# A change to a kernel

A Trainium2 kernel in raw Bass. Each change is traced through the code before it is run; then its result is given, and at the end why.

## The inputs

From the reference program:

~~~python
kernel_name = 'mk_perceiver_d1_seqx_r2_a6c956'
~~~

The reference program's inputs, by name, type and shape:

~~~text
x: float32 [8, 64, 512]
ctx_1024: float32 [8, 1601, 512]
L0_xattn_Wq: float32 [512, 512]
L0_xattn_bq: float32 [512]
L0_xattn_Wk: float32 [512, 512]
L0_xattn_bk: float32 [512]
L0_xattn_Wv: float32 [512, 512]
L0_xattn_bv: float32 [512]
L0_xattn_ln_gamma: float32 [512]
L0_xattn_ln_beta: float32 [512]
L0_attn_q_weight: float32 [512, 16, 32]
L0_attn_v_weight: float32 [512, 16, 32]
L0_attn_out_w: float32 [512, 512]
L0_attn_out_b: float32 [512]
L0_ffn_w_q: float32 [512, 512]
L0_ffn_w_k: float32 [512, 512]
L0_ffn_w_gate: float32 [512, 64]
L0_ffn_value_experts: float32 [8, 8, 512, 64]
L0_ffn_output_experts: float32 [8, 8, 64, 512]
~~~

## The kernel

This version passes the check below. Parts that the changes do not touch are left out, as marked.

~~~python
from contextlib import ExitStack
from math import sqrt
import concourse.bass as bass
from concourse import mybir
F32 = mybir.dt.float32
F32R = mybir.dt.float32r
BF16 = mybir.dt.bfloat16
ALU = mybir.AluOpType
ACT = mybir.ActivationFunctionType
AX_X = mybir.AxisListType.X
P = 128
MASKED = -1e30
LN_EPS = 1e-5
def perceiver_block(nc, a, out):
    B, S, D = a["x"].shape
    T = a["ctx_1024"].shape[1]
    N = B * S
    KC = D // P
    NT = N // P
    ROWS = 4
    CH = T // (P * ROWS)
    REM = T - CH * P * ROWS
    NSLOT = CH * ROWS + 1
    H1 = 16
    D1 = D // H1
    H2 = 8
    D2 = D // H2
    NE = 8
    NG = S // 16
    HALF = REM - 1
    INV1 = 1.0 / sqrt(D1)
# ... lines 32 to 37 stand in the diff
            return ctx.enter_context(nc.sbuf_tensor(name, shape, dt))
        def sem(name):
            return ctx.enter_context(nc.semaphore(name))
        raw = sb("raw", [P, NSLOT, D])
        hi = sb("hi", [P, NSLOT, D], F32R)
        lo = sb("lo", [P, NSLOT, D], F32R)
        xres = sb("xres", [P, NT, D])
# ... lines 45 to 48 left out
        wk = sb("wk", [P, KC, D])
# ... lines 50 to 56 left out
        psum_tmp = sb("psum_tmp", [P, D])
# ... lines 58 to 71 left out
        which = sb("which", [P, 32])
# ... lines 73 to 92 left out
        left, right, srow = raw[:, 12, :], raw[:, 11, :], raw[:, 10, :]
        row_terms = psum_tmp[:, :].rearrange("p (c j g q) -> p c j g q", c=KC, j=4, q=8)
        wv_again = raw[:, 4:8, :]
        wv_raw = sx[:, 4:8, :]
        z = sx[:, 0:4, :]
        tmp = raw[:, 9:11, :]
        wg_raw = raw[:, 8, :].rearrange("p (k n) -> p k n", n=P)
        wg_hi = hi[:, 8, :].rearrange("p (k n) -> p k n", n=P)
        wg_lo = lo[:, 8, :].rearrange("p (k n) -> p k n", n=P)
# ... lines 102 to 106 left out
        gate_rep = [wk, g32]
        o_buf = [mb, qT]
        gm_rows = nc.dram_tensor("gm_rows", [H2 * NE, N], F32).ap()
        ering = sxf[:, 2112:2112 + 2 * D].rearrange("p (r n) -> p r n", r=2)
        gateT = sxf[:, 3136:3136 + N]
        gsc = raw[:, 11, :].rearrange("p (r n) -> p r n", r=2)
        gates = gsc[:, 0, :]
        gsel = gsc[:, 1, :]
        gm = sxf[:, 3648:3648 + NT * H2 * NE]
        tie = sb("tie", [P, NT * H2 * NE])
        gmax = sb("gmax", [P, NT * H2])
        ps = ctx.enter_context(nc.psum_tensor("ps", [P, 8, 512], F32))
        acc, mir = ps[:, 0:3, :], ps[:, 3:6, :]
        bank = [ps[:, n, :] for n in range(8)]
        ld_x, ld_qv, ld_wq, ld_wv, ld_wk, ld_par, ld_beta = (sem(s) for s in ("ld_x", "ld_qv", "ld_wq", "ld_wv", "ld_wk", "ld_par", "ld_beta"))
        ld_ctx = [sem(f"ld_ctx{c}") for c in range(CH + 1)]
        ld_first, ld_second = sem("ld_first"), sem("ld_second")
        first_hi, first_lo = sem("first_hi"), sem("first_lo")
        ld_bk, ld_bv, ld_wv2, ld_wg = (sem(s) for s in ("ld_bk", "ld_bv", "ld_wv2", "ld_wg"))
        ld_w = [sem("ld_w0"), sem("ld_w1")]
        consts, bfconst, blank_set = sem("consts"), sem("bfconst"), sem("blank_set")
        c_mm, c_done, ld_bq = sem("c_mm"), sem("c_done"), sem("ld_bq")
        s_stats, s_aggr, s_var, s_rstd, s_norm = (
            [sem(f"{s}{n}") for n in range(4)] for s in ("s_stats", "s_aggr", "s_var", "s_rstd", "s_norm"))
        xT_mm, xT_hi, xT_lo = sem("xT_mm"), sem("xT_hi"), sem("xT_lo")
        w_hi, w_lo, wq_low = sem("w_hi"), sem("w_lo"), sem("wq_low")
        q_mm, q_done = sem("q_mm"), sem("q_done")
        ctx_hi, ctx_lo, ctx_sum, sum_out = (sem(s) for s in ("ctx_hi", "ctx_lo", "ctx_sum", "sum_out"))
        gram_mm, cr_act, ld_tail, g_tail, mir_mm, g_add, gt_mm, gh_done, gl_done = (
            sem(s) for s in ("gram_mm", "cr_act", "ld_tail", "g_tail", "mir_mm", "g_add", "gt_mm", "gh_done", "gl_done"))
        flip_done, turn_done, upflip_done, lower_done = (sem(s) for s in ("flip_done", "turn_done", "upflip_done", "lower_done"))
        m_mm, m_done, kv_mm, kv_done = (sem(s) for s in ("m_mm", "m_done", "kv_mm", "kv_done"))
        half_ones, s_mm, srow_done, sT_mm, s_done, r_mm, pick_done = (
            sem(s) for s in ("half_ones", "s_mm", "srow_done", "sT_mm", "s_done", "r_mm", "pick_done"))
        bk_near, rk_near, rv_sum, right_near, rb_done, r2_mm, r2_dve, r2_act = (
            sem(s) for s in ("bk_near", "rk_near", "rv_sum", "right_near", "rb_done", "r2_mm", "r2_dve", "r2_act"))
        att_mm, y_done, xb_done, z_done, x1_done, ob_done = (
            sem(s) for s in ("att_mm", "y_done", "xb_done", "z_done", "x1_done", "ob_done"))
        qq_done, vv_mm, vv_done, samepos_done = (sem(s) for s in ("qq_done", "vv_mm", "vv_done", "samepos_done"))
        d_mm, d_add, d_exp, sqb_mm, row_done, d_rec, nv_mm, nv_done, vv_ones = (
            sem(s) for s in ("d_mm", "d_add", "d_exp", "sqb_mm", "row_done", "d_rec", "nv_mm", "nv_done", "vv_ones"))
        lg_mm, mx_done, nm_done, e_done, eT_mm, eT_done = (
            sem(s) for s in ("lg_mm", "mx_done", "nm_done", "e_done", "eT_mm", "eT_done"))
        pT_mm, pT_hi, pT_lo, op_mm, x2_done = (sem(s) for s in ("pT_mm", "pT_hi", "pT_lo", "op_mm", "x2_done"))
        k_done, wg_hi_done, wg_lo_done, gl_mm, gT_done, gl2_mm, ge_done, g_step, gm_done = (
            sem(s) for s in ("k_done", "wg_hi_done", "wg_lo_done", "gl_mm", "gT_done", "gl2_mm", "ge_done", "g_step", "gm_done"))
        gmT_mm, gmT_done, gm_stored = (sem(s) for s in ("gmT_mm", "gmT_done", "gm_stored"))
        ld_rep = [sem("ld_rep0"), sem("ld_rep1")]
        v_zero, v_mm, v_gated, v_added = (sem(s) for s in ("v_zero", "v_mm", "v_gated", "v_added"))
        e_rec, e_scaled, num_mm, oT_done = (sem(s) for s in ("e_rec", "e_scaled", "num_mm", "oT_done"))
        o_mul, o_hi, o_lo, out_mm, fin, st_out = (sem(s) for s in ("o_mul", "o_hi", "o_lo", "out_mm", "fin", "st_out"))
# ... lines 158 to 160 left out
        def blocks(w):
            return w.rearrange("(k p) n -> p k n", p=P)
# ... lines 163 to 167 left out
            return slice(i * P, (i + 1) * P)
        def by_batch(t):
            return t.rearrange("p k (b q) -> p k b q", q=S)
        def vq_bank():
            return bank[7][:, 2 * P:3 * P]
        def num_tile(i):
            pair_of_banks = ps[:, 2 * (i // 2):2 * (i // 2) + 2, 2 * P * (i % 2):2 * P * (i % 2) + 2 * P]
            return pair_of_banks.rearrange("p b (k q) -> p k b q", q=S)
        def chunk(c):
# ... lines 177 to 182 stand in the diff
            return t[:, 15 * P:16 * P]
        def low_pairs(rows):
            return g32f[rows, P:16 * P].rearrange("p (m n) -> p m n", m=3)[:, :, 2 * P:4 * P].rearrange("p m (s n) -> p m s n", n=P)
        def quarters(n):
            return slice(D1 * (n // 4), D1 * (n // 4) + D1), slice(D1 * (n % 4), D1 * (n % 4) + D1)
        def lower(t):
            return t[:, P:16 * P].rearrange("p (m n) -> p m n", m=3)[:, :, 2 * P:4 * P]
# ... lines 190 to 210 left out
        def right_of(b):
            return raw[:, 4 + b, :] if b < B - 1 else psum_tmp[:, :]
# ... lines 213 to 217 left out
        def near4(rows):
            return hm4[rows, :].unsqueeze(1).unsqueeze(3).broadcast_to([rows.stop - rows.start, KC, 4, D1])
# ... lines 220 to 237 left out
            return bank[(7, 6, 4, 5)[i]]
        def three(pe, dst, wh, wl, xh, xl, first, last):
            pe.matmul(dst, wh, xh, start=first, stop=False)
            pe.matmul(dst, wh, xl, start=False, stop=False)
            return pe.matmul(dst, wl, xh, start=False, stop=last)
        @block.sync
        def _(sp):
# ... lines 245 to 251 stand in the diff
                        sp.dma_start(raw[rows, chunk(c), :], src).then_inc(ld_ctx[c], 16)
            def load_tail(b):
                sp.dma_start(tail_row, a["ctx_1024"][b, T - 1:T, :].broadcast_to([P, D])).then_inc(ld_tail, 16)
                sp.dma_start(tail_col[:, :], a["ctx_1024"][b, T - 1, :].rearrange("(k p) -> p k", p=P),
                             allow_slow_non_contiguous=True).then_inc(ld_tail, 16)
            def next_tail(b):
                sp.wait_ge(sum_out, b)
                sp.wait_ge(g_add, b * 6 - 5)
                load_tail(b)
            for t, n, landed in ((0, 1, ld_first), (1, 1, ld_second), (2, 2, ld_ctx[0])):
                sp.dma_start(raw[:, t:t + n, :], a["ctx_1024"][0, 0:P * ROWS, :].rearrange("(p r) d -> p r d", r=ROWS)[:, t:t + n, :]
                             ).then_inc(landed, 16)
            load_ctx(0, 1)
            sp.dma_start(xres[:, :, :], a["x"].rearrange("b s d -> (b s) d").rearrange("(i p) d -> p i d", p=P)).then_inc(ld_x, 16)
            load_ctx(0, 2)
# ... lines 267 to 284 stand in the diff
                next_tail(b)
            sp.wait_ge(ctx_lo, 4 * B)
            sp.wait_ge(ctx_sum, NADD * B)
            sp.dma_start(wv_again, blocks(a["WvT"])).then_inc(ld_wv2, 16)
            sp.dma_start(left[0:64, :], a["bk"].rearrange("(o d) -> o d", o=1).broadcast_to([64, D])).then_inc(ld_bk, 16)
            sp.dma_start(right, a["bv"].rearrange("(o d) -> o d", o=1).broadcast_to([P, D])).then_inc(ld_bv, 16)
            sp.dma_start(raw[:, half(0), :], blocks(a["qw"])).then_inc(ld_w[0], 16)
# ... lines 292 to 296 left out
            sp.dma_start(wv_raw, blocks(a["qw"])).then_inc(ld_qv, 16)
            sp.wait_ge(r2_mm, 2)
            sp.dma_start(raw[:, half(1), :], blocks(a["owT"])).then_inc(ld_w[1], 16)
            sp.wait_ge(gl_done, B + 2)
            sp.dma_start(g32[:, :, :], blocks(a["vw"])).then_inc(ld_qv, 16)
            sp.wait_ge(w_lo, 3)
            sp.dma_start(raw[:, half(0), :], blocks(a["wq2"])).then_inc(ld_w[0], 16)
            sp.wait_ge(wg_hi_done, 1)
            sp.dma_start(wg_raw[:, :, 0:H2 * NE], blocks(a["wg"])).then_inc(ld_wg, 16)
            sp.wait_ge(w_lo, 4)
            sp.wait_ge(nv_mm, KC)
            sp.dma_start(raw[:, half(1), :], blocks(a["wk2"])).then_inc(ld_w[1], 16)
            def load_expert(name, e, before):
                sp.wait_ge(w_lo, before)
                sp.dma_start(raw[:, half(e % 2), :], blocks(a[name][e])).then_inc(ld_w[e % 2], 16)
            def load_gates(e):
                rows = gm_rows.rearrange("(k hh e) n -> hh e k n", hh=2, e=NE)
                for hh in range(2):
                    sp.dma_start(gate_rep[e % 2][hh * D2:(hh + 1) * D2, :, :],
                                 rows[hh, e].unsqueeze(0).broadcast_to([D2, KC, N])).then_inc(ld_rep[e % 2], 16)
# ... lines 317 to 337 left out
        def _(pool):
# ... lines 339 to 355 left out
            hm = headmask[:, :].rearrange("p (h d) -> p h d", d=D1)
            pool.affine_select(out=hm, in_=hm, compare_op=ALU.is_ge, fill=0.0, base=0,
                               pattern=[[-D1, 4], [0, D1]], channel_multiplier=1).then_inc(consts, 1)
            pool.wait_ge(consts, 10 + NE)
            pool.affine_select(out=hm, in_=hm, compare_op=ALU.is_ge, fill=0.0, base=D1 - 1,
                               pattern=[[D1, 4], [0, D1]], channel_multiplier=-1).then_inc(consts, 1)
# ... lines 362 to 386 stand in the diff
                    if n:
                        pool.wait_ge(bfconst, n)
                    pool.affine_select(out=cz, in_=cz, compare_op=ALU.is_ge, fill=fill, base=base,
# ... lines 390 to 398 stand in the diff
            pool.wait_ge(sum_out, B)
            for i in range(NT):
                pool.tensor_tensor(xres[:, i, :], xres[:, i, :], beta[:, :], ALU.add).then_inc(xb_done, 1)
            for i in range(3):
                rstd_of(1, i)
                rstd_of(2, i)
# ... lines 405 to 427 left out
            with pool.Fori(0, NE) as e:
                add_values(e)
        @block.scalar
        def _(act):
            def xT_high(n, ks=range(KC)):
                for k in ks:
                    act.wait_ge(xT_mm, KC * (n + n // 2) + k + 1)
                    act.activation(gh[:, k, :], bank[xT_bank(n, k)][:, :], ACT.Copy).then_inc(xT_hi, 1)
            def ctx_high(b, c, first):
                r = chunk(c)
                act.wait_ge(ld_ctx[c], b * landed(c) + landed(c))
                if not first:
# ... lines 440 to 446 stand in the diff
                else:
                    act.wait_ge(ld_ctx[c], 16)
                r = ROWS * c + t
                act.activation(hi[:, r, :], raw[:, r, :], ACT.Copy).then_inc(first_hi if t < ROWS - 1 else ctx_hi, 1)
            def last_cross_rows():
                act.wait_ge(gram_mm, B * 4)
                for m in range(3):
                    act.activation(cross[:, m, :], bank[3 + m][:, :], ACT.Copy).then_inc(cr_act, 1)
                act.wait_ge(s_mm, 1)
                act.activation(srow, bank[7][:, :], ACT.Copy).then_inc(srow_done, 1)
            def turn(b, ns):
                if ns.start == 0:
                    act.wait_ge(flip_done, b * 7 + 7)
                for n in ns:
                    src, dst = quarters(n)
# ... lines 462 to 475 stand in the diff
                else:
                    act.wait_ge(m_mm, b * 4)
                    act.wait_ge(gl_done, b)
                act.wait_ge(g_add, b * 6 + 6)
                act.wait_ge(lower_done, b + 1)
                act.activation(gh[:, :, :], g32[:, :, :], ACT.Copy).then_inc(gh_done, 1)
            def m_copy(b, ms=range(KC)):
                for m in ms:
                    act.wait_ge(m_mm, b * 4 + m + 1)
                    act.activation(mb[:, m, :], bank[6 + m % 2][:, :], ACT.Copy).then_inc(m_done, 1)
            for c in range(3):
                for t in range(ROWS):
                    first_high(c, t)
            ctx_high(0, 3, True)
            act.wait_ge(ld_wq, 16)
# ... lines 491 to 507 stand in the diff
                turn(b, range(0, 5))
                m_copy(b - 1, (0,))
# ... lines 510 to 519 stand in the diff
                gh_high(b)
            turn_between_copies(1)
            rest_of(1)
            with act.Fori(2, B - 1) as b:
                ctx_high(b + 1, 0, False)
                turn_between_copies(b)
                rest_of(b)
            last_cross_rows()
            def w_high(n, slot, count):
                act.wait_ge(ld_w[slot], 16 * count)
                act.activation(hi[:, half(slot), :], raw[:, half(slot), :], ACT.Copy).then_inc(w_hi, 1)
            m_copy(B - 2, (0,))
            act.wait_ge(sT_mm, 1)
            act.activation(scol[:, :, :].rearrange("p k (b r) -> p k b r", r=4),
                           bank[7][:, :].rearrange("p (k b r) -> p k b r", k=KC, b=B)[:, :, :, 0:4], ACT.Copy).then_inc(s_done, 1)
            m_copy(B - 2, (1,))
            w_high(W_Q1, 0, 1)
            m_copy(B - 2, (2,))
            def right_part(b):
                act.wait_ge(right_near, 1)
                act.activation(right_of(b), right, ACT.Copy, scale=batch_of[:, b:b + 1]).then_inc(rb_done, 1)
            def last_gh_high():
# ... lines 542 to 544 left out
                act.activation(upper(ghf, 5 * P), upper(g32f, 5 * P), ACT.Copy).then_inc(gh_done, 1)
                act.activation(last_block(ghf), last_block(g32f), ACT.Copy).then_inc(gh_done, 1)
                act.wait_ge(gt_mm, 1)
                act.activation(lower(ghf), mir[:, 0:2, :].rearrange("p m n -> p (m n)")[:, 0:6 * P].rearrange("p (m n) -> p m n", m=3),
                               ACT.Copy).then_inc(gh_done, 1)
            def group_spread(n):
                act.wait_ge(r2_mm, n + 1)
                src = group_bank(n).rearrange("p (m d) -> p m d", d=D1)
                dst = kv[:, groups[n][0]:groups[n][1], :].rearrange("p b (c j d) -> p (b c) j d", j=4, d=D1)
                for j in range(4):
                    act.activation(dst[:, :, j, :], src, ACT.Copy, scale=headmask[:, D1 * j:D1 * j + 1]).then_inc(r2_act, 1)
            for b in range(4):
                right_part(b)
            m_copy(B - 2, (3,))
# ... lines 559 to 561 left out
            act.activation(kv[:, B - 2, 0:P], bank[6][:, 0:P], ACT.Copy).then_inc(kv_done, 1)
            for b in range(4, 7):
                right_part(b)
            m_copy(B - 1, (0,))
            group_spread(2)
            right_part(B - 1)
            m_copy(B - 1, (1,))
            w_high(W_OUT, 1, 1)
            m_copy(B - 1, (2, 3))
            def xT_pair_high(n, h):
                for k in range(KC):
                    act.wait_ge(xT_mm, pair_base(n, h) + k + 1)
                    act.activation(gh[:, k, pair(h)], bank[xT_bank(n, k)][:, pair(h)], ACT.Copy).then_inc(xT_hi, 1)
            xT_pair_high(1, 0)
            xT_pair_high(1, 1)
            for k in range(KC):
                act.wait_ge(q_mm, KC + k + 1)
                act.activation(grouped(qT[:, k, :]), natural(q1_bank(k)[:, :]), ACT.Copy).then_inc(q_done, 1)
# ... lines 580 to 583 left out
            def values_out(g):
                act.wait_ge(vv_mm, g + 1)
                act.activation(vv[:, g, :, 0:D1], vv_bank(g)[:, :].rearrange("p (h d) -> p h d", d=D1), ACT.Copy,
                               scale=INV1).then_inc(vv_done, 1)
            def near_high(c):
                act.wait_ge(pT_mm, c + 1)
                act.activation(natural(wvh[:, c, :]), grouped(turn_bank(c)[:, :]), ACT.Copy).then_inc(pT_hi, 1)
# ... lines 591 to 601 left out
            act.activation(wg_hi, wg_raw, ACT.Copy).then_inc(wg_hi_done, 1)
# ... lines 603 to 617 left out
            for k in range(KC):
                act.wait_ge(q_mm, 2 * KC + k + 1)
                act.activation(qT[:, k, :], q2_bank(k)[:, :], ACT.Copy, scale=SCALE2).then_inc(q_done, 1)
            w_high(W_VE, 0, 3)
            act.wait_ge(gl_mm, 1)
            act.activation(gateT[0:H2 * NE, :], bank[0][0:H2 * NE, :], ACT.Copy).then_inc(gT_done, 1)
# ... lines 624 to 627 left out
            def expert_high(w, used):
                act.wait_ge(ld_w[w % 2], 16 * (3 + w // 2))
                act.wait_ge(used[0], used[1])
                act.activation(hi[:, half(w % 2), :], raw[:, half(w % 2), :], ACT.Copy).then_inc(w_hi, 1)
            for e in range(NE):
# ... lines 633 to 636 left out
                if e == 0:
                    act.wait_ge(gmT_mm, 1)
                    act.activation(gmT, bank[2][0:H2 * NE, :], ACT.Copy).then_inc(gmT_done, 1)
            def o_high(e, i):
                act.wait_ge(o_mul, NT * e + i + 1)
                act.activation((wvh, gh)[e][:, :, of_tile(i)], o_buf[e][:, :, of_tile(i)], ACT.Copy).then_inc(o_hi, 1)
# ... lines 643 to 649 left out
            for e in range(2, NE):
                expert_high(NE + e, (out_mm, e - 1))
                act.wait_ge(o_mul, parts(e))
                act.activation((wvh, gh)[e % 2][:, :, :], o_buf[e % 2][:, :, :], ACT.Copy).then_inc(o_hi, 1)
        @block.tensor
        def _(pe):
# ... lines 656 to 698 left out
            def gram(b, first, between=None):
                for c in range(CH + 1):
                    r = chunk(c)
                    if not first or c == CH:
                        pe.wait_ge(ctx_lo, b * 4 + c + 1)
                    for t in range(r.start, r.stop):
                        if first and c < CH:
                            if t == 0:
                                pe.wait_ge(first_hi, 1)
                            elif t < r.stop - 1:
                                pe.wait_ge(first_lo, (ROWS - 1) * c + t - r.start + 1)
# ... lines 710 to 716 stand in the diff
                        if start and not first:
                            pe.wait_ge(g_add, b * 6 - 3)
                        block = [slice(m * P, (m + 1) * P) for m in range(KC)]
                        hb = hi[:, t, :].rearrange("p (j n) -> p j n", n=P)
                        lb = lo[:, t, :].rearrange("p (j n) -> p j n", n=P)
                        high = ((block[0], acc[:, 0, 0:3 * P], hb[:, 0:3, :], True, False), (block[1], acc[:, 1, 0:3 * P], hb[:, 1:4, :], True, False),
                                (block[2], acc[:, 2, 0:2 * P], hb[:, 2:4, :], True, True), (block[3], acc[:, 2, 2 * P:4 * P], hb[:, 0:4:3, :], False, True))
                        def high_product(m):
                            cols, dst, x, opens, closes = high[m]
                            if t < CH * ROWS:
                                pe.matmul(dst, hi[:, t, cols], x, start=start and opens, stop=t == CH * ROWS - 1 and closes,
                                          skip_group_check=True)
                        if first and start:
# ... lines 730 to 732 left out
                        w = hi[:, t, block[0]]
                        if not (first and start):
# ... lines 735 to 737 left out
                        w = hi[:, t, block[1]]
                        if not (first and start):
# ... lines 740 to 742 left out
                        w = hi[:, t, block[2]]
                        if not (first and start):
                            high_product(2)
                        pe.matmul(mir[:, 0, :], w, lb, start=start, stop=stop, skip_group_check=True)
                        w = hi[:, t, block[3]]
                        if not (first and start):
# ... lines 749 to 751 left out
            def last_mirror():
# ... lines 753 to 756 left out
                for m, row in enumerate(((blk(c01, 0), blk(c01, 2), blk(c2, 0)),
                                         (blk(c01, 3), blk(c2, 1), blk(c3, 1)),
                                         (blk(c2, 2), blk(c3, 2), blk(c01, 1), blk(c3, 3)))):
                    for n, src in enumerate(row):
                        mm = pe.transpose(mir[:, m, n * P:(n + 1) * P], src, ident[:, :])
                mm.then_inc(mir_mm, 1)
            def last_g_transposes():
                pe.wait_ge(g_add, B * 6)
                for n, (row, col) in enumerate(((3, 0), (0, 1), (0, 2), (1, 2), (1, 3), (2, 3))):
                    mm = pe.transpose(mir[:, n // 4, (n % 4) * P:(n % 4 + 1) * P], g32[:, row, col * P:(col + 1) * P], ident[:, :])
                mm.then_inc(gt_mm, 1)
            def m_part(b, m, first):
# ... lines 769 to 775 stand in the diff
                    pe.wait_ge(kv_done, b)
                if not (first and m < 2):
                    pe.wait_ge(m_done, b * 4 + m - 1)
                for k in range(KC):
                    rows = slice(m * P, (m + 1) * P)
                    mm = three(pe, bank[6 + m % 2][:, :], gh[:, k, rows], gl[:, k, rows], wvh[:, k, :], wvl[:, k, :],
                               k == 0, k == KC - 1)
                mm.then_inc(m_mm, 1)
            def kv_part(b, cs=range(KC)):
                if cs.start == 0:
                    pe.wait_ge(m_done, b * 4 + 4)
                for c in cs:
                    for k in range(KC):
                        for j in range(4):
                            cols = slice(c * P + D1 * j, c * P + D1 * j + D1)
                            mm = pe.matmul(head_block(bank[6], c, j), wk[:, k, cols], mb[:, k, cols],
                                           start=(k == 0), stop=(k == KC - 1))
                if cs.stop == KC:
                    mm.then_inc(kv_mm, 1)
            def last_kv_part():
                b = B - 1
                for k in range(KC):
# ... lines 798 to 800 left out
                    for c in range(KC):
                        for j in range(4):
                            cols = slice(c * P + D1 * j, c * P + D1 * j + D1)
                            pe.matmul(head_block(bank[6], c, j), wk[:, k, cols], mb[:, k, cols],
# ... lines 805 to 811 left out
            def products_of(b, first):
                for m in range(KC):
                    m_part(b, m, first)
            def run_in():
                pe.wait_ge(blank_set, 1)
                for _ in range(9):
                    pe.matmul(bank[7][:, :], blank[:, 0:P], blank[:, :], start=True, stop=True)
            run_in()
            gram(0, True)
# ... lines 821 to 832 stand in the diff
                pe.wait_ge(m_done, 4 * (B - 2))
                for odd in range(2):
                    for j in range(4):
                        mm = pe.matmul(bank[7][32 * j:32 * j + 32, :], halves[:, 16 - 16 * odd:48 - 16 * odd], sx[:, 2 * j + odd, :],
                                       start=(odd == 0), stop=(odd == 1))
                mm.then_inc(s_mm, 1)
# ... lines 839 to 843 left out
            def sum_rows():
# ... lines 845 to 847 left out
                for step in range(2):
                    for n in range(2):
                        k = 2 * n + step
                        pe.matmul(bank[0][64 + 32 * n:96 + 32 * n, :], scol[:, k, :], wk[:, k, :], start=(step == 0), stop=(step == 1))
                        mm = pe.matmul(bank[0][32 * n:32 * n + 32, :], scol[:, k, :], wv_again[:, k, :], start=(step == 0), stop=(step == 1))
                mm.then_inc(r_mm, 1)
            def group_corrections(n):
                first, end = groups[n]
# ... lines 856 to 861 left out
                pe.matmul(group_bank(n), ident[:, :], kv[:, first:end, 0:P], start=True, stop=False, skip_group_check=True)
                pe.wait_ge(rb_done, end)
                at = group_bank(n).rearrange("p (b m) -> p b m", m=P)
                for c in range(KC):
                    for j in range(4):
                        cols = slice(c * P + D1 * j, c * P + D1 * j + D1)
                        mm = pe.matmul(at[D1 * j:D1 * j + D1, :, D1 * c:D1 * c + D1], left[:, cols], raw[:, 4 + first:4 + end, cols],
                                       start=False, stop=True, skip_group_check=True)
                mm.then_inc(r2_mm, 1)
            def attend(i):
# ... lines 872 to 879 left out
                elif i < NT - 1:
# ... lines 881 to 902 left out
            kv_part(B - 2)
# ... lines 904 to 923 left out
            def project_1(n, cs):
                for c in cs:
                    if n == 0:
                        pe.wait_ge(y_done, (3, 2, 0, 4)[c])
                    for k in range(KC):
# ... lines 929 to 931 left out
                        mm = three(pe, q1_bank(c)[:, pair(n)], hi[:, k, cols], lo[:, k, cols], gh[:, k, pair(n)], gl[:, k, pair(n)],
# ... lines 933 to 1036 left out
            def out_part(i, ks):
                for k in ks:
                    pe.wait_ge(pT_lo, k + 1)
                    rows = slice(i * P, (i + 1) * P)
                    mm = three(pe, out_bank(i)[:, :], wvh[:, k, rows], wvl[:, k, rows], hi[:, 4 + k, :], lo[:, 4 + k, :],
# ... lines 1042 to 1062 left out
            def queries(c, h):
                if h == 0:
                    pe.wait_ge(x2_done, c + 1)
                for k in range(KC):
# ... lines 1067 to 1069 left out
                    mm = three(pe, q2_bank(c)[:, pair(h)], hi[:, k, cols], lo[:, k, cols], gh[:, k, pair(h)], gl[:, k, pair(h)],
# ... lines 1071 to 1073 left out
            def keys(c):
                for k in range(KC):
                    cols = slice(c * P, (c + 1) * P)
                    mm = three(pe, bank[2 + c][:, :], hi[:, 4 + k, cols], lo[:, 4 + k, cols], gh[:, k, :], gl[:, k, :],
# ... lines 1078 to 1124 left out
            def value_block(e, i):
                if e:
                    pe.wait_ge(v_gated, e * NT + i - 3)
                for k in range(KC):
                    rows = slice(i * P, (i + 1) * P)
                    mm = three(pe, bank[4 + i][:, :], gh[:, k, rows], gl[:, k, rows], hi[:, 4 * (e % 2) + k, :],
                               lo[:, 4 * (e % 2) + k, :], k == 0, k == KC - 1)
# ... lines 1132 to 1161 left out
            def output_products(e):
                pe.wait_ge(w_lo, e + (7 + NE))
                bh, bl = ((wvh, wvl), (gh, gl))[e % 2]
                for i in range(NT):
# ... lines 1166 to 1172 left out
                    elif i == 0:
                        pe.wait_ge(o_lo, parts(e))
                    for k in range(KC):
                        rows = slice(i * P, (i + 1) * P)
                        mm = three(pe, bank[4 + i][:, :], bh[:, k, rows], bl[:, k, rows], hi[:, 4 * (e % 2) + k, :],
                                   lo[:, 4 * (e % 2) + k, :], e == 0 and k == 0, e == NE - 1 and k == KC - 1)
# ... lines 1179 to 1185 left out
        def _(dve):
            def norm_front(n, i):
                src = xn if n == 1 else xres
                dve.bn_stats(stats[:, i, :], src[:, i, :]).then_inc(s_stats[n], 1)
# ... lines 1190 to 1193 left out
            def norm_back(n, i):
                src = xn if n == 1 else xres
                dve.wait_ge(s_rstd[n], i + 1)
                dve.tensor_scalar(xn[:, i, :], src[:, i, :], mv[:, i, 0:1], rstd[:, i:i + 1],
                                  ALU.subtract, ALU.mult).then_inc(s_norm[n], 1)
            def xT_low(n, ks=range(KC)):
                for k in ks:
                    dve.wait_ge(xT_hi, KC * (n + n // 2) + k + 1)
                    dve.tensor_tensor(gl[:, k, :], bank[xT_bank(n, k)][:, :], gh[:, k, :].bitcast(F32), ALU.subtract).then_inc(xT_lo, 1)
            def query_copy(k):
                dve.wait_ge(q_mm, k + 1)
                dve.tensor_scalar(qT[:, k, :], bank[6 + k % 2][:, :], bq[:, k:k + 1], INV1, ALU.add, ALU.mult).then_inc(q_done, 1)
            def ctx_low(b, c):
# ... lines 1207 to 1213 stand in the diff
                dve.wait_ge(gram_mm, b * 4 + 4)
                dve.wait_ge(ld_tail, b * 32 + 32)
                if not first:
                    dve.wait_ge(gl_done, b)
                    dve.wait_ge(lower_done, b)
                for m, cols in enumerate((slice(0, 3), slice(1, 4), slice(2, 4), slice(0, 4, 3))):
                    n = 3 if m < 2 else 2
# ... lines 1221 to 1224 left out
            def straight_sums(b):
                dve.wait_ge(g_tail, b * 4 + 4)
                if isinstance(b, int) and b == B - 1:
# ... lines 1228 to 1241 left out
            def flip_low(b):
                dve.wait_ge(gram_mm, b * 4 + 4)
                if not isinstance(b, int) or b > 0:
                    dve.wait_ge(lower_done, b)
                row2, row3, rows01 = by_block(mir[:, 0, :]), by_block(mir[:, 1, :]), by_block(mir[:, 2, :])
                for dst, src in ((flipped[:, 0:2, :], rows01[:, 0:4:2, :]), (flipped[:, 2, :], rows01[:, 3, :]), (flipped[:, 8, :], rows01[:, 1, :]),
                                 (flipped[:, 3:5, :], row2[:, 1:3, :]), (flipped[:, 6, :], row2[:, 0, :]),
                                 (flipped[:, 5, :], row3[:, 2, :]), (flipped[:, 7:10:2, :], row3[:, 1:4:2, :])):
                    dve.transpose(dst, src).then_inc(flip_done, 1)
            def turned_sums(b):
                dve.wait_ge(g_add, b * 6 + 3)
                dve.wait_ge(turn_done, b + 1)
                g = upper(g32f, 5 * P)[:, :, 0:2 * P]
                dve.tensor_tensor(g, g, kv[:, 0:3, P:3 * P], ALU.add).then_inc(g_add, 1)
                g = g32f[:, 2 * P:12 * P].rearrange("p (m n) -> p m n", m=2)[:, :, 0:P]
                dve.tensor_tensor(g, g, by_block(kv[:, 3, P:3 * P]), ALU.add).then_inc(g_add, 1)
                g = by_block(g32[:, 3, :])[:, 0:4:3, :]
                dve.tensor_tensor(g, g, by_block(kv[:, 4, P:3 * P]), ALU.add).then_inc(g_add, 1)
            def flip_up(b):
                dve.wait_ge(g_add, b * 6 + 6)
                t = upflip.rearrange("p m s n -> p (m s) n")
                g = by_block(g32f)
                for dst, src in ((t[:, 1:3, :], g[:, 1:3, :]), (t[:, 3:5, :], g[:, 6:8, :]), (t[:, 5, :], g[:, 11, :]), (t[:, 0, :], g[:, 12, :])):
                    dve.transpose(dst, src).then_inc(upflip_done, 1)
            def gl_low(b):
                dve.wait_ge(gh_done, b + 1)
                dve.tensor_tensor(gl[:, :, :], g32[:, :, :], gh[:, :, :].bitcast(F32), ALU.subtract).then_inc(gl_done, 1)
# ... lines 1269 to 1274 left out
            def sum_copy(b):
                dve.wait_ge(ctx_sum, b * NADD + NADD)
                dve.wait_ge(ld_tail, b * 32 + 32)
                dve.scalar_tensor_tensor(out=sx[:, b, :], in0=tail_row, scalar=ident[:, 0:1], in1=psum_tmp[:, :],
                                         op0=ALU.mult, op1=ALU.add).then_inc(sum_out, 1)
            def first_low(c, t):
                if t < ROWS - 1:
                    dve.wait_ge(first_hi, (ROWS - 1) * c + t + 1)
                else:
                    dve.wait_ge(ctx_hi, c + 1)
                r = ROWS * c + t
                dve.tensor_tensor(lo[:, r, :], raw[:, r, :], hi[:, r, :].bitcast(F32), ALU.subtract
                                  ).then_inc(first_lo if t < ROWS - 1 else ctx_lo, 1)
            dve.memset(blank[:, :], 0.0).then_inc(blank_set, 1)
            for c in range(2):
                for t in range(ROWS):
# ... lines 1291 to 1300 left out
            ctx_low(0, 3)
            xT_low(0, (0, 1))
            def wq_part(ks, done):
                dve.tensor_tensor(wvl[:, ks, :], mb[:, ks, :], wvh[:, ks, :].bitcast(F32), ALU.subtract).then_inc(done, 1)
            dve.wait_ge(w_hi, 1)
            wq_part(slice(0, 3), wq_low)
            xT_low(0, (2, 3))
            wq_part(slice(3, 4), w_lo)
# ... lines 1309 to 1325 stand in the diff
            ctx_low(1, 3)
            gl_low(0)
            ctx_low(2, 0)
            dve.tensor_reduce(samepos[:, :], ident[:, :].rearrange("p (m q) -> p q m", q=8), AX_X, ALU.add).then_inc(samepos_done, 1)
            dve.wait_ge(samepos_done, 1)
            dve.tensor_scalar(apart[:, :], samepos[:, :], 1.0, -MASKED, ALU.subtract, ALU.mult).then_inc(samepos_done, 1)
# ... lines 1332 to 1335 left out
            def sums_of(b):
# ... lines 1337 to 1340 left out
                turned_sums(b)
                flip_up(b)
                ctx_low(b + 1, 1)
                kv_keep(b - 1)
                ctx_low(b + 1, 2)
                ctx_low(b + 1, 3)
                gl_low(b)
            sums_of(1)
            with dve.Fori(2, B - 1) as b:
                ctx_low(b + 1, 0)
                sums_of(b)
            def w_low(n, slot):
                dve.wait_ge(w_hi, n + 3)
                dve.tensor_tensor(lo[:, half(slot), :], raw[:, half(slot), :], hi[:, half(slot), :].bitcast(F32),
                                  ALU.subtract).then_inc(w_lo, 1)
# ... lines 1356 to 1377 left out
            def last_gl_low():
                dve.wait_ge(gh_done, B + 1)
                dve.tensor_tensor(upper(glf, 5 * P), upper(g32f, 5 * P), upper(ghf, 5 * P).bitcast(F32), ALU.subtract).then_inc(gl_done, 1)
                dve.tensor_tensor(last_block(glf), last_block(g32f), last_block(ghf).bitcast(F32), ALU.subtract).then_inc(gl_done, 1)
                dve.wait_ge(gh_done, B + 2)
                dve.tensor_tensor(lower(glf), mir[:, 0:2, :].rearrange("p m n -> p (m n)")[:, 0:6 * P].rearrange("p (m n) -> p m n", m=3),
                                  lower(ghf).bitcast(F32), ALU.subtract).then_inc(gl_done, 1)
            def part1_out(i):
# ... lines 1386 to 1393 left out
                dve.scalar_tensor_tensor(out=z[:, i, :], in0=xn[:, i, :], scalar=mv[:, i, 0:1], in1=gamma[:, :],
                                         op0=ALU.subtract, op1=ALU.mult).then_inc(z_done, 1)
# ... lines 1396 to 1403 left out
            def xT_pair_low(n, h, ks):
                for k in ks:
                    dve.wait_ge(xT_hi, pair_base(n, h) + k + 1)
                    dve.tensor_tensor(gl[:, k, pair(h)], bank[xT_bank(n, k)][:, pair(h)], gh[:, k, pair(h)].bitcast(F32),
                                      ALU.subtract).then_inc(xT_lo, 1)
# ... lines 1409 to 1456 left out
            def near_low(c):
                dve.wait_ge(pT_hi, c + 1)
                dve.tensor_tensor(natural(wvl[:, c, :]), grouped(turn_bank(c)[:, :]), natural(wvh[:, c, :].bitcast(F32)),
                                  ALU.subtract).then_inc(pT_lo, 1)
# ... lines 1461 to 1473 left out
            dve.tensor_tensor(wg_lo, wg_raw, wg_hi.bitcast(F32), ALU.subtract).then_inc(wg_lo_done, 1)
# ... lines 1475 to 1515 left out
            def link(ins):
                step[0] += 1
                ins.then_inc(g_step, 1)
# ... lines 1519 to 1548 left out
            def expert_lo(w):
                dve.wait_ge(w_hi, w + 7)
                dve.tensor_tensor(lo[:, half(w % 2), :], raw[:, half(w % 2), :], hi[:, half(w % 2), :].bitcast(F32),
                                  ALU.subtract).then_inc(w_lo, 1)
# ... lines 1553 to 1573 left out
            def o_low(e, i):
                dve.wait_ge(o_hi, NT * e + i + 1)
                dve.tensor_tensor((wvl, gl)[e][:, :, of_tile(i)], o_buf[e][:, :, of_tile(i)], (wvh, gh)[e][:, :, of_tile(i)].bitcast(F32),
                                  ALU.subtract).then_inc(o_lo, 1)
# ... lines 1578 to 1601 left out
            for e in range(2, NE):
# ... lines 1603 to 1607 left out
                dve.tensor_tensor((wvl, gl)[e % 2][:, :, :], o_buf[e % 2][:, :, :], (wvh, gh)[e % 2][:, :, :].bitcast(F32),
                                  ALU.subtract).then_inc(o_lo, 1)
# ... lines 1610 to 1612 left out
def kernel(x, ctx_1024, L0_xattn_Wq, L0_xattn_bq, L0_xattn_Wk, L0_xattn_bk, L0_xattn_Wv, L0_xattn_bv,
# ... lines 1614 to 1618 left out
    D = x.shape[-1]
    E = L0_ffn_value_experts.shape[0]
    host = {
        "x": x, "ctx_1024": ctx_1024,
        "WqT": L0_xattn_Wq.T, "WkT": L0_xattn_Wk.T, "WvT": L0_xattn_Wv.T,
# ... lines 1624 to 1641 left out
~~~

## The check

Each version is built for the chip and then run in the instruction-level simulator with its race detector on. The run must end, and the outputs must be finite and agree with the reference within bounds. A version can fail by a data race, a semaphore race, a deadlock, NaN or inf, wrong values, a read of memory that it has not written, or a refusal by the build. The simulator fills memory that was never written with NaN and refuses most reads of bytes that still belong to an earlier tile. The race detector takes semaphore waits and drains, with what follows from them, as order. Queue order serves between TensorE's matmuls and transposes, except in the row-tile case below; on another engine it does not order a compute instruction's write after an earlier compute instruction's read, whatever the distance. It also counts as data races, when nothing orders them, two engines on one PSUM bank and 32-partition quadrant, reads included; two matmuls from different row tiles of one tiling mode into one bank and quadrant; and two Pool instructions in which different Q7 cores both read or both write the same 16 partitions, the cores being counted from each operand's start partition. A wait on an engine's compute instruction covers its earlier compute instructions. Most reads of SBUF or PSUM bytes last written under another tensor's name are refused, padding included.

## Change 1, to the kernel above

~~~diff
--- before.py
+++ after.py
@@ -32,6 +32,8 @@
     SCALE2 = float(D2) ** -0.5
     NADD = NSLOT - 1
     SUMMED = [ROWS * c + ROWS - 1 for c in range(CH)] + [NADD]
+    FIRST_ORDER = [*range(ROWS, NSLOT), *range(ROWS)]
+    FIRST_SUMMED = [NADD, ROWS - 1, 2 * ROWS - 1, 2 * ROWS]
     assert (N, D, KC, NT, CH, NG) == (512, 512, 4, 4, 3, 4) and 2 * HALF == P
     with ExitStack() as ctx:
         def sb(name, shape, dt=F32):
@@ -177,6 +179,10 @@
             return slice(ROWS * c, ROWS * c + ROWS) if c < CH else slice(CH * ROWS, CH * ROWS + 1)
         def landed(c):
             return 16 if c < CH else 32
+        def in_wk(b, c):
+            return isinstance(b, int) and b == 1 and c == 0
+        def ctx_rows(b, c):
+            return wk[:, :, :] if in_wk(b, c) else raw[:, chunk(c), :]
         def upper(t, bank_step):
             return t[:, 0:3 * bank_step].rearrange("p (m n) -> p m n", m=3)[:, :, 0:3 * P]
         def last_block(t):
@@ -245,7 +251,7 @@
             def load_ctx(b, c):
                 if c < CH:
                     src = a["ctx_1024"][b, c * P * ROWS:(c + 1) * P * ROWS, :].rearrange("(p r) d -> p r d", r=ROWS)
-                    sp.dma_start(raw[:, chunk(c), :], src).then_inc(ld_ctx[c], 16)
+                    sp.dma_start(ctx_rows(b, c), src).then_inc(ld_ctx[c], 16)
                 else:
                     src = a["ctx_1024"][b, CH * P * ROWS:T - 1, :].rearrange("p (r d) -> p r d", r=1)
                     for rows in (slice(0, HALF), slice(HALF, P)):
@@ -267,18 +273,19 @@
             load_ctx(0, 3)
             load_tail(0)
             sp.dma_start(mb[:, :, :], blocks(a["WqT"])).then_inc(ld_wq, 16)
+            load_ctx(1, 0)
             sp.dma_start(wv_raw, blocks(a["WvT"])).then_inc(ld_wv, 16)
             sp.dma_start(bq[:, :], a["bq"].rearrange("(k p) -> p k", p=P), allow_slow_non_contiguous=True).then_inc(ld_bq, 16)
             def next_ctx(b, c):
                 sp.wait_ge(ctx_sum, b * NADD + (SUMMED[c] - NADD))
                 load_ctx(b, c)
-            next_ctx(1, 0)
-            next_ctx(1, 1)
-            sp.dma_start(wk[:, :, :], blocks(a["WkT"])).then_inc(ld_wk, 16)
-            next_ctx(1, 2)
-            next_ctx(1, 3)
+            for c in range(1, CH + 1):
+                sp.wait_ge(ctx_sum, FIRST_SUMMED[c])
+                load_ctx(1, c)
             sp.dma_start(beta, a["beta"].rearrange("(o d) -> o d", o=1).broadcast_to([P, D])).then_inc(ld_beta, 16)
             next_tail(1)
+            sp.wait_ge(ctx_sum, NADD + SUMMED[0])
+            sp.dma_start(wk[:, :, :], blocks(a["WkT"])).then_inc(ld_wk, 16)
             with sp.Fori(2, B) as b:
                 for c in range(CH + 1):
                     next_ctx(b, c)
@@ -362,25 +369,26 @@
             def rstd_of(n, i):
                 pool.wait_ge(s_var[n], i + 1)
                 pool.tensor_tensor(rstd[:, i:i + 1], vareps[:, i:i + 1], expo[:, 0:1], ALU.pow).then_inc(s_rstd[n], 1)
-            def sums(b, first):
-                n = 0
-                for t in range(1, NSLOT):
+            def sums(b, order):
+                def rows(t):
+                    return wk[:, t, :] if in_wk(b, t // ROWS) else raw[:, t, :]
+                for n, t in enumerate(order[1:]):
                     c, k = (t // ROWS, P) if t < CH * ROWS else (CH, HALF)
-                    if first and t == 1:
+                    if n == 0 or t % ROWS == 0:
+                        pool.wait_ge(ld_ctx[c], b * landed(c) + landed(c))
+                    if order is FIRST_ORDER and t == 0:
                         pool.wait_ge(ld_first, 16)
                         pool.wait_ge(ld_second, 16)
+                    if n:
+                        pool.wait_ge(ctx_sum, b * NADD + n)
+                    elif order is FIRST_ORDER:
                         pool.wait_ge(wq_low, 1)
-                    elif t % ROWS == 0 or t == (2 if first else 1):
-                        pool.wait_ge(ld_ctx[c], b * landed(c) + landed(c))
-                    if t > 1:
-                        pool.wait_ge(ctx_sum, b * NADD + n)
-                    elif not first:
+                    else:
                         pool.wait_ge(sum_out, b)
-                    if t in SUMMED:
+                    if t % ROWS == ROWS - 1 or t == NSLOT - 1:
                         pool.wait_ge(ctx_lo, b * 4 + c + 1)
-                    pool.tensor_tensor(psum_tmp[0:k, :], (raw[:, 0, :] if t == 1 else psum_tmp[0:k, :]), raw[0:k, t, :],
+                    pool.tensor_tensor(psum_tmp[0:k, :], psum_tmp[0:k, :] if n else rows(order[0]), rows(t)[0:k, :],
                                        ALU.add).then_inc(ctx_sum, 1)
-                    n += 1
             def masks():
                 cz = causal[:, :].rearrange("p (r j) -> p r j", j=S)
                 for n, (fill, base, step) in enumerate(((MASKED, -S, -1), (0.0, -S, 0), (MASKED, 0, -1))):
@@ -390,9 +398,10 @@
                                        pattern=[[0, 2 * KC], [step, S]], channel_multiplier=1).then_inc(bfconst, 1)
             for i in range(NT):
                 rstd_of(0, i)
-            sums(0, True)
-            with pool.Fori(1, B) as b:
-                sums(b, False)
+            sums(0, FIRST_ORDER)
+            sums(1, [*range(NSLOT)])
+            with pool.Fori(2, B) as b:
+                sums(b, [*range(NSLOT)])
             masks()
             pool.wait_ge(s_norm[0], NT)
             pool.wait_ge(ld_beta, 16)
@@ -440,7 +449,7 @@
                     act.wait_ge(gram_mm, b * 4 + c - 3)
                 if c == CH:
                     act.activation(lo[0:HALF, r, :], raw[0:HALF, r, :], ACT.Copy, scale=0.5)
-                act.activation(hi[:, r, :], raw[:, r, :], ACT.Copy).then_inc(ctx_hi, 1)
+                act.activation(hi[:, r, :], ctx_rows(b, c), ACT.Copy).then_inc(ctx_hi, 1)
             def first_high(c, t):
                 if c == 0 and t < 2:
                     act.wait_ge((ld_first, ld_second)[t], 16)
@@ -462,14 +471,12 @@
                     ins = act.activation(turned[dst, :, :, src], flipped[src, :, dst].rearrange("p (r s) n -> p r s n", s=2), ACT.Copy)
                 if ns.stop == 16:
                     ins.then_inc(turn_done, 1)
-            def lower_blocks(b, ns=range(16)):
-                if ns.start == 0:
-                    act.wait_ge(upflip_done, b * 4 + 4)
-                for n in ns:
+            def lower_blocks(b):
+                act.wait_ge(upflip_done, b * 4 + 4)
+                for n in range(16):
                     src, dst = quarters(n)
                     ins = act.activation(low_pairs(dst)[:, :, :, src], upflip[src, :, :, dst], ACT.Copy)
-                if ns.stop == 16:
-                    ins.then_inc(lower_done, 1)
+                ins.then_inc(lower_done, 1)
             def gh_high(b):
                 if isinstance(b, int) and b == 0:
                     act.wait_ge(q_mm, KC)
@@ -491,17 +498,16 @@
             act.activation(wvh[:, :, :], mb[:, :, :], ACT.Copy).then_inc(w_hi, 1)
             xT_high(0, (0, 1))
             xT_high(0, (2, 3))
-            turn(0, range(0, 8))
             ctx_high(1, 0, False)
-            turn(0, range(8, 16))
+            turn(0, range(0, 10))
             ctx_high(1, 1, False)
+            turn(0, range(10, 16))
             act.wait_ge(ld_wv, 16)
             act.wait_ge(q_mm, KC)
             act.activation(wvh[:, :, :], wv_raw, ACT.Copy).then_inc(w_hi, 1)
-            lower_blocks(0, range(0, 8))
             ctx_high(1, 2, False)
             ctx_high(1, 3, False)
-            lower_blocks(0, range(8, 16))
+            lower_blocks(0)
             gh_high(0)
             ctx_high(2, 0, False)
             def turn_between_copies(b):
@@ -510,10 +516,9 @@
                 turn(b, range(5, 10))
                 m_copy(b - 1, (1,))
                 turn(b, range(10, 16))
-                m_copy(b - 1, (2,))
+                m_copy(b - 1, (2, 3))
+            def rest_of(b):
                 ctx_high(b + 1, 1, False)
-                m_copy(b - 1, (3,))
-            def rest_of(b):
                 ctx_high(b + 1, 2, False)
                 ctx_high(b + 1, 3, False)
                 lower_blocks(b)
@@ -710,7 +715,7 @@
                             else:
                                 pe.wait_ge(ctx_lo, c + 1)
                         start, stop = t == 0, t == NSLOT - 1
-                        if between and t == 2:
+                        if between and t == 1:
                             between()
                         if first and t >= NSLOT - 3 and t != NSLOT - 2:
                             first_transposes((t - NSLOT + 3) // 2)
@@ -769,7 +774,6 @@
                 if first and m == 0:
                     pe.wait_ge(w_lo, 2)
                     pe.wait_ge(q_done, KC)
-                    pe.wait_ge(ld_wk, 16)
                 if m == 0:
                     pe.wait_ge(gl_done, b + 1 if not isinstance(b, int) or b < B - 1 else B + 2)
                 if not first and m == 0:
@@ -821,12 +825,11 @@
             first_queries(range(KC))
             gram(1, False)
             products_of(0, True)
+            pe.wait_ge(ld_wk, 16)
             with pe.Fori(2, B - 1) as b:
-                kv_part(b - 2)
-                gram(b, False)
+                gram(b, False, lambda: kv_part(b - 2))
                 products_of(b - 1, False)
-            kv_part(B - 3, range(0, 2))
-            gram(B - 1, False, lambda: kv_part(B - 3, range(2, KC)))
+            gram(B - 1, False, lambda: kv_part(B - 3))
             def row_sums():
                 pe.wait_ge(half_ones, 2)
                 pe.wait_ge(sum_out, B)
@@ -1207,7 +1210,7 @@
                 r = chunk(c)
                 rows = slice(0, P) if c < CH else slice(HALF, P)
                 dve.wait_ge(ctx_hi, b * 4 + c + 1)
-                dve.tensor_tensor(lo[rows, r, :], raw[rows, r, :], hi[rows, r, :].bitcast(F32), ALU.subtract).then_inc(ctx_lo, 1)
+                dve.tensor_tensor(lo[rows, r, :], ctx_rows(b, c)[rows, :, :], hi[rows, r, :].bitcast(F32), ALU.subtract).then_inc(ctx_lo, 1)
             def by_block(t):
                 return t.rearrange("p (m n) -> p m n", n=P)
             def with_tail(b, first):
@@ -1309,17 +1312,17 @@
             flip_low(0)
             dve.wait_ge(ld_bq, 16)
             query_copy(0)
+            ctx_low(1, 0)
+            query_copy(1)
             with_tail(0, True)
             straight_sums(0)
-            query_copy(1)
-            ctx_low(1, 0)
             query_copy(2)
+            ctx_low(1, 1)
             query_copy(3)
-            ctx_low(1, 1)
+            turned_sums(0)
+            flip_up(0)
             dve.wait_ge(consts, 11 + NE)
             sum_copy(0)
-            turned_sums(0)
-            flip_up(0)
             dve.wait_ge(w_hi, 2)
             dve.tensor_tensor(wvl[:, :, :], wv_raw, wvh[:, :, :].bitcast(F32), ALU.subtract).then_inc(w_lo, 1)
             ctx_low(1, 2)
~~~

### Trace

1. The hunks in order.
 - Constants: `FIRST_ORDER = [4..12, 0..3]`, `FIRST_SUMMED = [12, 3, 7, 8]`.
 - Helpers: `in_wk(1, 0)` is true only for Python ints. `ctx_rows` gives `wk` for batch 1 chunk 0, otherwise `raw`.
 - SP: `load_ctx(1, 0)` goes into `wk` right after the `mb` load, incrementing `ld_ctx[0]`. Chunks 1 to 3 of batch 1 wait on `FIRST_SUMMED`. The `WkT` load moves after `next_tail(1)` behind `ctx_sum >= 15`.
 - Pool: `sums` takes an order, and batch 1 is unrolled.
 - ScalarE: `ctx_high` source changes, `turn` is re-split, `lower_blocks` is no longer split, and `m_copy` order changes.
 - TensorE: the `ld_wk` wait moves, and `kv_part` goes inside `gram` at t = 1.
 - VectorE: `ctx_low` source changes, and the batch-0 calls are reordered.

2. Sizes. CH = 3, NSLOT = 13, NADD = 12, SUMMED = [3, 7, 11, 12]. `wk` is [P, 4, 512] and the DMA source is [P, 4, 512], so the shapes agree. `wk` is fp32 like `raw`, so the Copy, subtract and Pool add operands stay legal in SBUF. No space is added.

3. `sums(0, FIRST_ORDER)` by hand. n=0 adds slots 4 and 5; n=2 is t=7 (ctx_sum 3); n=6 is t=11 (7); n=7 is t=12 (8); n=8 is t=0; n=11 is t=3 (12). `FIRST_SUMMED` matches all four. At t = 7, 11, 12, 3 it waits `ctx_lo >= 2, 3, 4, 1`. Thus ScalarE and VectorE have finished reading a raw chunk before SP overwrites it. Slot 12 adds only 64 partitions onto a full `psum_tmp`, which n=0 wrote whole.

4. `sums(1, range)`. n=0 waits `ld_ctx[0] >= 32` and `sum_out >= 1`, then reads `wk` slots 0 and 1. At t=3 it waits `ctx_lo >= 5` and brings ctx_sum to 15. `sp.wait_ge(ctx_sum, NADD + SUMMED[0])` is 15, so `WkT` lands only after all three engines have read the context in `wk`. `next_ctx(2, 0)` also waits 24 + 3 - 12 = 15, and raw slots 0 to 3 of batch 0 were finished at 12.

5. Does the early DMA into `wk` disturb its semaphore? SP issues, in order: slots 0, 1 and 2:4 (`ld_first`, `ld_second`, `ld_ctx[0]` +16), `load_ctx(0, 1)`, `xres`, `load_ctx(0, 2)`, `load_ctx(0, 3)`, `load_tail(0)`, `mb`, then `load_ctx(1, 0)` with `.then_inc(ld_ctx[c], 16)`, c = 0. No `sp.wait_ge` stands among these. The removed `next_ctx(1, 0)` carried `ctx_sum >= 0*12 + 12 + 3 - 12 = 3`, which came only after Pool had waited on the first load of `ld_ctx[0]`.

6. Who waits for the first 16? ScalarE in `first_high(0, 2)`: `act.wait_ge(ld_ctx[c], 16)` with c = 0, then it reads `raw[:, 2, :]`. Pool at t=0 also waits `0*16 + 16 = 16` and later reads slots 2 and 3. Two DMAs with +16 each on `ld_ctx[0]` can now be in flight before either wait is met.

7. Could issue order on SP separate them? The Trainium skill's page "DMA: Bandwidth & Descriptors" says completion is not FIFO per issuing engine. It also says that two DMAs in flight on one semaphore can let a wait pass on the later one's early engine increments, before the earlier has landed. Several large loads lie between the two, which makes the mix unlikely in time, but no wait closes it. The value 16 can be met by different increments.

8. Does another pair in the printed code already do this? `ld_ctx[3]` and `ld_tail` receive two DMAs but are waited for at 32, the full sum. `ld_ctx[c]` for later batches is issued behind `ctx_sum`, after the earlier wait. The first three loads even have three separate semaphores. The new pattern is therefore unlike its printed neighbours.

9. ScalarE and VectorE order in batch 0. ScalarE: `ctx_high(1,0)`, turn 0–9, `ctx_high(1,1)`, turn 10–15, then `q_mm >= 4`. VectorE: `flip_low(0)`, `query_copy(0)`, `ctx_low(1,0)`, `query_copy(1)`, tail sums, `query_copy(2)`, `ctx_low(1,1)`, `query_copy(3)`, `turned_sums(0)`. `ctx_low(1,1)` needs ctx_hi 6, which ScalarE gives after waiting only for flip_done 7 and `ld_ctx[1] >= 32`; SP loads that at ctx_sum 3. `turn_done` comes before ScalarE's `q_mm` wait. `sum_copy(0)` waits ctx_sum 12, and Pool needs only ctx_lo up to 4. No cycle appears.

10. TensorE. For b=2 at t=1, `kv_part(0)` waits `m_done >= 4`. ScalarE gives that from `m_copy(0, ...)` in `turn_between_copies(1)`, whose `m_mm` comes from `products_of(0)`, issued earlier. `kv_part` writes bank 6 while gram uses banks 0 to 5, and `m_done` 4 covers the reader of bank 6. VectorE's `kv_keep(0)` follows `ctx_low(2,1)`, while of the chunks t=1 needs only chunk 0, ctx_lo 9, and the g_add 9 waited for at t=0 comes from `straight_sums(1)`, ahead of `kv_keep(0)`. `m_part` of the next products still waits `kv_done`. The `ld_wk` wait stands before the Fori, hence before the first printed `kv_part`; the first `wk` read as weights is covered.

11. `ctx_high` in the loops: b+1 from `Fori` is not an int, and `ctx_high(2, 0, False)` has b = 2, so both read `raw`. `ctx_low(1, 0)` and `ctx_high(1, 0)` both take `wk`, as Pool does through `rows(t)`. The sources are consistent.

12. Weighing. Sums, buffer reuse and cross-engine waits hold on the printed lines. What is left is step 5: the unguarded second increment of `ld_ctx[0]` against two waits for 16. It is present on every schedule as a missing order, and met at the very start by ScalarE's wait. The stale read of raw slots 2 and 3 is its possible consequence and ranks second. The forecast is a semaphore race on `ld_ctx[0]`.

Verdict before the run: it fails with a semaphore race (chance of passing: 12 in 100).

### Result

The version failed with a semaphore race.

~~~text
SemaphoreRace: Activation (I-493) waits for semaphore $107 ld_ctx0 >= 16, which can be met by SP (I-54) (incremented it to 16) and also by SP (I-63) (incremented it to 32): on hardware the wait may pass after either.
~~~

## Trying a fix

Steps 5 to 7 found it: Activation (I-493) waits ld_ctx0 >= 16 for SP's I-54, while SP's I-63, the early load into wk, adds its 16 unguarded. SP must first wait for the first 16; one wait orders both consumers and leaves later counts unchanged.

~~~diff
--- before.py
+++ after.py
@@ -274,4 +274,5 @@
             load_tail(0)
             sp.dma_start(mb[:, :, :], blocks(a["WqT"])).then_inc(ld_wq, 16)
+            sp.wait_ge(ld_ctx[0], 16)
             load_ctx(1, 0)
             sp.dma_start(wv_raw, blocks(a["WvT"])).then_inc(ld_wv, 16)
~~~

The second load now issues only after the first load's full 16, so its increments follow those counted by ScalarE and Pool. The awaited DMA is already issued and depends on no later SP work, so no cycle arises. Batch 1 still uses wk, and thresholds 32 and above stay right. The remaining risk is a fault in the reordered products or in left-out lines that the first message hid. Chance of passing: 83 in 100.

The patched version passed the check.

The run confirms that `sp.wait_ge(ld_ctx[0], 16)` removes the race and that no other fault shows in the check; the patched version was not run on a chip. It is a cure, and the early load into `wk` stays. Given up is any overlap of SP's issue of that load, and of the loads behind it, with the landing of slots 2 and 3. No other printed load needs the same wait.

## Why change 1 failed

For a `wait_ge` that counts a DMA's increment, as here, an increment left uncounted is safe only if it is ordered after the wait or after the increments that the wait counted. Before the change, `ctx_sum >= 3` gave that order: Pool's third sum follows `ctx_lo >= 1`, hence ScalarE's waits too.

On a chip the result could be wrong: the Trainium skill's "DMA: Bandwidth & Descriptors" records stale partitions seen on trn2 in this pattern.

The trace in hindsight. The forecast of the trace was right. Steps 5 to 7 decided it: the issue list without a wait, the waits for 16, and the lack of completion order.

Step 9 is false in "after waiting only for flip_done 7 and `ld_ctx[1] >= 32`": `ctx_high(1, 1)` also waits for `gram_mm` >= 4 + 1 - 3 = 2. It is false too in "Pool needs only ctx_lo up to 4": Pool also waits for `wq_low` and the loads. Neither makes a cycle.

Step 12 miscounts "two waits for 16": `first_high` waits at t = 2 and t = 3, and Pool once, so three.

Steps 9 and 10 judged cycles and `kv_keep` with parts left out. The patched version, which keeps those orders, settles them for the simulator.

To carry over. When a DMA is issued earlier and its `ctx_sum` wait goes, check whether that wait also separated its increments from an earlier load on the same semaphore; if so, and if no other order takes its place, a wait for the first 16 no longer proves that the first load landed.
